# Reordering of the attention-to-FFN chain for the first three pairs on the scalar, vector and tensor engines, with the matching wait in `qt`

A Trainium2 kernel in raw Bass, reviewed for correctness before it was run.

## The reference

~~~python
import numpy as np
import jax
import jax.numpy as jnp
def _softmax(x, axis=-1):
    return jax.nn.softmax(x, axis=axis)
def _gelu(x):
    return jax.nn.gelu(x, approximate=True)
def _silu(x):
    return jax.nn.silu(x)
def _sigmoid(x):
    return jax.nn.sigmoid(x)
def _layernorm(x, axis=-1, eps=1e-05):
    m = jnp.mean(x, axis=axis, keepdims=True)
    v = jnp.var(x, axis=axis, keepdims=True)
    return (x - m) / jnp.sqrt(v + eps)
def _scatter_add(tgt, idx, src, axis=0):
    return tgt.at[idx].add(src)
def _segment_sum(src, seg, n):
    return jax.ops.segment_sum(src, seg, n)
kernel_name = 'mk_metaformer_d1_conv_nchw256_r4_5e6be4'
def setup_inputs(seed: int=0):
    np.random.seed(seed)
    _w = jnp.asarray
    def _rec_inputs():
        import jax
        import jax.numpy as jnp
        _gk = jax.random.key(seed)
        x = 7.22e-05 + 1 * jax.random.normal(jax.random.fold_in(_gk, 1), (8, 64, 16, 16), jnp.float32)
        return x
    x = _rec_inputs()
    def _L0_conv_setup():
        import jax, jax.numpy as jnp
        import numpy as np
        from jax import lax
        DIM = 8
        EPS_ATT = 1e-15
        BN_EPS = 1e-05
        def _relu_linear_att(qkv):
            B, C, H, W = qkv.shape
            n_heads = C // (3 * DIM)
            t = qkv.reshape(B, n_heads, 3 * DIM, H * W).transpose(0, 1, 3, 2)
            q = jax.nn.relu(t[..., :DIM])
            k = jax.nn.relu(t[..., DIM:2 * DIM])
            v = t[..., 2 * DIM:]
            v = jnp.concatenate([v, jnp.ones(v.shape[:-1] + (1,), v.dtype)], axis=-1)
            kv = jnp.einsum('bhnd,bhne->bhde', k, v)
            out = jnp.einsum('bhnd,bhde->bhne', q, kv)
            out = out[..., :-1] / (out[..., -1:] + EPS_ATT)
            return out.transpose(0, 1, 3, 2).reshape(B, n_heads * DIM, H, W)
        key = jax.random.key(seed)
        ks = jax.random.split(key, 6)
        s = 0.05
        x = jax.random.normal(ks[0], (8, 64, 16, 16), dtype=jnp.float32)
        w_qkv = jax.random.normal(ks[1], (192, 64), dtype=jnp.float32) * s
        w_dw = jax.random.normal(ks[2], (192, 1, 5, 5), dtype=jnp.float32) * s
        w_pw = jax.random.normal(ks[3], (24, 8, 8), dtype=jnp.float32) * s
        w_proj = jax.random.normal(ks[4], (64, 128), dtype=jnp.float32) * s
        bn_gamma = jnp.ones((64,), dtype=jnp.float32)
        bn_beta = jnp.zeros((64,), dtype=jnp.float32)
        bn_mean = jnp.zeros((64,), dtype=jnp.float32)
        bn_var = jnp.ones((64,), dtype=jnp.float32)
        return {'x': x, 'w_qkv': w_qkv, 'w_dw': w_dw, 'w_pw': w_pw, 'w_proj': w_proj, 'bn_gamma': bn_gamma, 'bn_beta': bn_beta, 'bn_mean': bn_mean, 'bn_var': bn_var}
    _L0_conv_all = _L0_conv_setup()
    _L0_conv_in = {k: v for k, v in _L0_conv_all.items() if k in ('w_qkv', 'w_dw', 'w_pw', 'w_proj', 'bn_gamma', 'bn_beta', 'bn_mean', 'bn_var')}
    del _L0_conv_all
    def _L0_ffn_setup():
        import jax, jax.numpy as jnp
        import numpy as np
        TOP_K = 2
        key = jax.random.key(seed)
        ks = jax.random.split(key, 4)
        B, L, D, H, E = (8, 1024, 64, 256, 8)
        s = 0.02
        return {'x': jax.random.normal(ks[0], (B, L, D), jnp.float32), 'Wg': jax.random.normal(ks[1], (D, E), jnp.float32) * s, 'bg': jnp.zeros((E,), jnp.float32), 'W1': jax.random.normal(ks[2], (E, D, H), jnp.float32) * s, 'b1': jnp.zeros((E, H), jnp.float32), 'W2': jax.random.normal(ks[3], (E, H, D), jnp.float32) * s, 'b2': jnp.zeros((E, D), jnp.float32)}
    _L0_ffn_all = _L0_ffn_setup()
    _L0_ffn_in = {k: v for k, v in _L0_ffn_all.items() if k in ('Wg', 'bg', 'W1', 'b1', 'W2', 'b2')}
    del _L0_ffn_all
    return {'x': x, 'L0_conv_w_qkv': _L0_conv_in['w_qkv'], 'L0_conv_w_dw': _L0_conv_in['w_dw'], 'L0_conv_w_pw': _L0_conv_in['w_pw'], 'L0_conv_w_proj': _L0_conv_in['w_proj'], 'L0_conv_bn_gamma': _L0_conv_in['bn_gamma'], 'L0_conv_bn_beta': _L0_conv_in['bn_beta'], 'L0_conv_bn_mean': _L0_conv_in['bn_mean'], 'L0_conv_bn_var': _L0_conv_in['bn_var'], 'L0_ffn_Wg': _L0_ffn_in['Wg'], 'L0_ffn_bg': _L0_ffn_in['bg'], 'L0_ffn_W1': _L0_ffn_in['W1'], 'L0_ffn_b1': _L0_ffn_in['b1'], 'L0_ffn_W2': _L0_ffn_in['W2'], 'L0_ffn_b2': _L0_ffn_in['b2']}
def reference(x, L0_conv_w_qkv, L0_conv_w_dw, L0_conv_w_pw, L0_conv_w_proj, L0_conv_bn_gamma, L0_conv_bn_beta, L0_conv_bn_mean, L0_conv_bn_var, L0_ffn_Wg, L0_ffn_bg, L0_ffn_W1, L0_ffn_b1, L0_ffn_W2, L0_ffn_b2):
    import jax
    import jax.numpy as jnp
    def _L0_conv_ref(x, w_qkv, w_dw, w_pw, w_proj, bn_gamma, bn_beta, bn_mean, bn_var):
        import jax, jax.numpy as jnp
        import numpy as np
        from jax import lax
        DIM = 8
        EPS_ATT = 1e-15
        BN_EPS = 1e-05
        def _relu_linear_att(qkv):
            B, C, H, W = qkv.shape
            n_heads = C // (3 * DIM)
            t = qkv.reshape(B, n_heads, 3 * DIM, H * W).transpose(0, 1, 3, 2)
            q = jax.nn.relu(t[..., :DIM])
            k = jax.nn.relu(t[..., DIM:2 * DIM])
            v = t[..., 2 * DIM:]
            v = jnp.concatenate([v, jnp.ones(v.shape[:-1] + (1,), v.dtype)], axis=-1)
            kv = jnp.einsum('bhnd,bhne->bhde', k, v)
            out = jnp.einsum('bhnd,bhde->bhne', q, kv)
            out = out[..., :-1] / (out[..., -1:] + EPS_ATT)
            return out.transpose(0, 1, 3, 2).reshape(B, n_heads * DIM, H, W)
        B, _, H, W = x.shape
        qkv = jnp.einsum('bchw,oc->bohw', x, w_qkv)
        C3 = qkv.shape[1]
        dw = lax.conv_general_dilated(qkv, w_dw, window_strides=(1, 1), padding=[(2, 2), (2, 2)], feature_group_count=C3, dimension_numbers=('NCHW', 'OIHW', 'NCHW'))
        G = w_pw.shape[0]
        pw = jnp.einsum('bgihw,goi->bgohw', dw.reshape(B, G, C3 // G, H, W), w_pw)
        pw = pw.reshape(B, C3, H, W)
        ms = jnp.concatenate([qkv, pw], axis=1)
        att = _relu_linear_att(ms)
        out = jnp.einsum('bchw,oc->bohw', att, w_proj)
        inv = bn_gamma / jnp.sqrt(bn_var + BN_EPS)
        out = out * inv[None, :, None, None] + (bn_beta - bn_mean * inv)[None, :, None, None]
        return out
    def _L0_ffn_ref(x, Wg, bg, W1, b1, W2, b2):
        import jax, jax.numpy as jnp
        import numpy as np
        TOP_K = 2
        B, L, D = x.shape
        E = W1.shape[0]
        xf = x.reshape(-1, D)
        gate_logits = xf @ Wg + bg
        top_w, top_i = jax.lax.top_k(gate_logits, TOP_K)
        top_w = jax.nn.softmax(top_w, axis=-1)
        w_dense = jnp.sum(jax.nn.one_hot(top_i, E, dtype=xf.dtype) * top_w[..., None], axis=1)
        out = jnp.zeros_like(xf)
        for e in range(E):
            h = jax.nn.gelu(xf @ W1[e] + b1[e], approximate=False)
            out = out + w_dense[:, e:e + 1] * (h @ W2[e] + b2[e])
        return out.reshape(B, L, D)
    def _gn(v, G=32, eps=1e-05):
        B_, C_, H_, W_ = v.shape
        g = v.reshape(B_, G, C_ // G, H_, W_)
        m = jnp.mean(g, axis=(2, 3, 4), keepdims=True)
        s = jnp.var(g, axis=(2, 3, 4), keepdims=True)
        return ((g - m) / jnp.sqrt(s + eps)).reshape(v.shape)
    def _ln_c(v, eps=1e-06):
        m = jnp.mean(v, axis=1, keepdims=True)
        s = jnp.var(v, axis=1, keepdims=True)
        return (v - m) / jnp.sqrt(s + eps)
    def _ln_t(v, eps=1e-05):
        m = jnp.mean(v, axis=-1, keepdims=True)
        s = jnp.var(v, axis=-1, keepdims=True)
        return (v - m) / jnp.sqrt(s + eps)
    def _to_tokens(v):
        B_, C_, H_, W_ = v.shape
        return v.reshape(B_, C_, H_ * W_).transpose(0, 2, 1)
    def _from_tokens(t, like):
        B_, C_, H_, W_ = like.shape
        return t.transpose(0, 2, 1).reshape(B_, C_, H_, W_)
    x = x + _L0_conv_ref(_ln_c(x), L0_conv_w_qkv, L0_conv_w_dw, L0_conv_w_pw, L0_conv_w_proj, L0_conv_bn_gamma, L0_conv_bn_beta, L0_conv_bn_mean, L0_conv_bn_var)
    t = _to_tokens(x)
    t = t + _L0_ffn_ref(_ln_t(t), L0_ffn_Wg, L0_ffn_bg, L0_ffn_W1, L0_ffn_b1, L0_ffn_W2, L0_ffn_b2)
    x = _from_tokens(t, x)
    return x
_drawn_inputs = setup_inputs
def setup_inputs(seed=0):
    import zlib
    import numpy as np
    out = dict(_drawn_inputs(seed))
    spreads = {'L0_conv_bn_gamma': (1.0, 0.6),
     'L0_conv_bn_beta': (0.0, 0.1),
     'L0_conv_bn_mean': (0.0, 0.1),
     'L0_conv_bn_var': (1.0, 0.6),
     'L0_ffn_bg': (0.0, 0.1),
     'L0_ffn_b1': (0.0, 0.674),
     'L0_ffn_b2': (0.0, 0.1)}
    factors = {'L0_conv_w_dw': 8.0, 'L0_conv_w_pw': 8.0, 'L0_ffn_W1': 3.048}
    for name, (base, spread) in spreads.items():
        noise = np.random.default_rng([zlib.crc32(name.encode()), seed]).standard_normal(out[name].shape)
        drawn = base * np.exp(spread * noise) if base else spread * noise
        out[name] = jnp.asarray(drawn.astype(out[name].dtype))
    for name, factor in factors.items():
        out[name] = (out[name] * factor).astype(out[name].dtype)
    return out
~~~

## The kernel before

This version passed the check below.

Parts that the change does not touch are left out, as marked.

~~~python
from contextlib import ExitStack
import concourse.bass as bass
from concourse import mybir
import numpy as np
F32 = mybir.dt.float32
F32R = mybir.dt.float32r
ALU = mybir.AluOpType
ACT = mybir.ActivationFunctionType
AX = mybir.AxisListType
B, C, H, W = 8, 64, 16, 16
N = H * W
G, I = 24, 8
QKV = G * I
DY = DX = 5
PAD = DY // 2
HEADS = 16
HD = HEADS * I
HH = HD // 2
KW = HH + 1
NW = HD + HEADS
E, HID, KC = 8, 256, 2
PAIRS = B // 2
PARTS = 2
OF_PART = PAIRS // PARTS
TILES = 4
PT = TILES * 128
LN_C_EPS, LN_T_EPS, BN_EPS, ATT_EPS = 1e-6, 1e-5, 1e-5, 1e-15
C_HEAD = 0
C_PAR = C_HEAD + HEADS
C_IOTA = C_PAR + 2
C_OWN = C_IOTA + E
C_BEFORE = C_OWN + 1
C_END = C_BEFORE + 1
LOW = 64
SPAN = 11
BLOCK = 4
SHIFTS = 8
LATE_SIZE = 4608
# ... lines 39 to 51 left out
def build(nc, x, w_qkv, w_dw, w_pw, w_proj, vectors, wg, w1, b1, w2, b2, consts, select, out):
    ctx = ExitStack()
    with ctx:
        def sb(name, shape, dt=F32):
            return ctx.enter_context(nc.sbuf_tensor(name, shape, dt))
        def sem(name):
            return ctx.enter_context(nc.semaphore(name))
        X = sb("X", [128, 4 * N])
        CEN = sb("CEN", [128, 128])
        IDT = sb("IDT", [128, 128])
        CST = sb("CST", [128, C_END])
        SEL = sb("SEL", [DX * I, SPAN * I])
        WD = sb("WD", [DX * I, G * DY])
        PW = sb("PW", [128, G, I])
        WQ = sb("WQ", [128, QKV])
        WQC = sb("WQC", [128, QKV])
        WARM = sb("WARM", [128, 128])
        WP = sb("WP", [128, C])
        VEC = sb("VEC", [128, 4 * C + E])
        WG = sb("WG", [128, E])
# ... lines 72 to 75 left out
        BIAS = sb("BIAS", [128, C])
        INV = sb("INV", [128, 5, C])
        EPS2 = sb("EPS2", [128, 1])
        HALF = sb("HALF", [128, TILES])
        EULER = sb("EULER", [128, 16])
        EPS1 = sb("EPS1", [128, 1])
        WPS = sb("WPS", [128, 2, C])
        WPM = sb("WPM", [128, 1])
        WGS = sb("WGS", [128, 2, E], F32R)
        WT = sb("WT", [2 * OF_PART * E, PARTS, N])
        W1H, W1L = sb("W1H", [128, E * HID], F32R), sb("W1L", [128, E * HID], F32R)
        PWQ = sb("PWQ", [128, 3, 2, I])
        RS = sb("RS", [128, SHIFTS, 2 * 3 * DY])
        BANDS = sb("BANDS", [128, 3 * 2 * DY, SHIFTS * I])
        LATE = sb("LATE", [128, LATE_SIZE])
        XP = sb("XP", [128, 4 * N])
        WY = sb("WY", [128, 4, N])
        STATS = sb("STATS", [128, 16, 6])
        VAR1 = sb("VAR1", [128, 4, 16])
        DEV1 = sb("DEV1", [128, 16])
        NWT = sb("NWT", [128, 3, 16])
        R1 = sb("R1", [128, 8, 2])
        MS = sb("MS", [128, 16, 3 * HD])
        MSQ = sb("MSQ", [128, PAIRS, 3, 8, BLOCK, I])
        HEADWISE = sb("HEADWISE", [128, 3 * 2 * 640 + 2 * 4 * 512])
        QP = HEADWISE[:, 0:3840].rearrange("p (q g s j t) -> p q g s j t", q=3, g=2, s=PAIRS, j=5)
        CV = HEADWISE[:, 3840:].rearrange("p (n r t) -> p n r t", n=2, r=4)
        XB = sb("XB", [128, 2, 16, C])
        XBM = sb("XBM", [128, 16])
        SQ2 = sb("SQ2", [128, 2, TILES, C + 1])
        KR = sb("KR", [128, PAIRS, 4, HD])
        VM = sb("VM", [128, PAIRS, 2, 4, 2, KW])
        KV = sb("KV", [128, 2, 2, NW])
        DEN = sb("DEN", [128, 2, TILES, HEADS])
        SM = sb("SM", [128, PAIRS, 2, TILES])
        XS = sb("XS", [128, PAIRS, PT], F32R)
        PLACE = sb("PLACE", [128, 16, E], mybir.dt.uint32)
        GAP = sb("GAP", [128, 5, 16])
        WDN = sb("WDN", [128, 2, PAIRS, 2, E])
# ... lines 115 to 121 left out
        HRING, IN_MS = 16, 12
        SIZE_H, SIZE_W = (HRING - IN_MS) * PT, 2 * E * N
        hidden_more = HEADWISE[:, 0:SIZE_H].rearrange("p (a b) -> p a b", b=PT)
        WB = HEADWISE[:, SIZE_H:SIZE_H + SIZE_W].rearrange("p (a b c) -> p a b c", a=2, b=E)
        X2 = HEADWISE[:, SIZE_H + SIZE_W:SIZE_H + SIZE_W + 8 * 2 * C].rearrange("p (a b c) -> p a b c", a=8, b=2)
        XC2 = HEADWISE[:, SIZE_H + SIZE_W + 8 * 2 * C:SIZE_H + SIZE_W + 12 * 2 * C].rearrange("p (a b c) -> p a b c", a=2, c=C)
        QT = late(2, 2, N)
        ATT = late(2, TILES, HD)
        ATTT = late(2, PT)
        XHL = late(2, TILES, 2, C)
        LOGITS = late(16, E)
        LARGEST = late(16, E)
        ONEHOT = late(2, 16, E)
        def hidden(n):
            slot = n % HRING
            return MS[:, :, :].rearrange("p j c -> p (j c)")[:, PT * slot:PT * slot + PT] if slot < IN_MS \
                else hidden_more[:, slot - IN_MS, :]
        WH = W1[:, 0:2 * PT].rearrange("p (k t) -> p k t", k=2)
        outs = XP[:, :].rearrange("p (s n) -> p s n", s=PAIRS)
        PAR = CST[:, C_PAR:C_PAR + 2]
        PS = ctx.enter_context(nc.psum_tensor("PS", [128, 8, 512], F32))
        SOFTMAX_PARTS = slice(0, OF_PART * TILES), slice(OF_PART * TILES, PAIRS * TILES)
        STATS_BANKS, WQC_BANK, WARM_BANK = (0, 1, 6, 2), 7, 7
        WARM_UPS, WARM_UPS_BEFORE_CONV, TILE_BANKS = 3, 1, (7, 5)
        RS_BANK = 3
        XT_BANKS = (4, 5)
        QKV_BANKS = (0, 1), (2, 6), (3, 4), (5, 7)
        TURNED_BANKS = (0, 1), (2, 6), (3, 4)
        CONV_BANKS = (5, 7, 0, 1), (6, 2, 3, 4)
        BACK_BANKS, BACK_Q_BANKS = (7, 0, 5, 4), (3, 1, 2, 3)
        CHAIN_BANK = (6, 0, 2, 4)
        H_FEW, H_MANY, FEW = (6, 7), (0, 1, 6, 7), 6
        Y_BANKS, LAST_Y_BANKS = (2, 3, 4), (2, 3, 4, 5, 6, 7, 0, 1)
        TOKEN_BANK = 5
        GATE_BANKS = 1, 4
        QUAD = 4
        WEIGHTED, ADDED_BY_POOL = 6, 4
# ... lines 159 to 173 left out
        band_p, conv_ready, cv_v, cv_s = sem("band_p"), sem("conv_ready"), sem("cv_v"), sem("cv_s")
        back_turned, q_turned, q_first, q_placed, q_added = sem("back_turned"), sem("q_turned"), sem("q_first"), sem("q_placed"), sem("q_added")
        xt_ready, xb_copied, xb_ready = sem("xt_ready"), sem("xb_copied"), sem("xb_ready")
        inv_ready, wps_ready = sem("inv_ready"), sem("wps_ready")
# ... lines 178 to 185 left out
        A_KV, A_NUM, A_ATTT, A_XT = 1, 2, 3, 4
        B_QT, B_NUM, B_PROJ = 1, 2, 3
# ... lines 188 to 208 left out
        def h_bank(n):
            return H_FEW[n % 2] if n < FEW else H_MANY[(n - FEW) % 4]
        def h_before(n):
            return max((m for m in range(n) if h_bank(m) == h_bank(n)), default=None)
# ... lines 213 to 223 left out
        def y_part(s, e):
            bank, at = (LAST_Y_BANKS[min(e, WEIGHTED)], 0) if s == PAIRS - 1 else (Y_BANKS[(E * s + e) // 2 % 3], N * (e % 2))
            return bank, at, at + N
        def band_factors(q, g):
# ... lines 228 to 232 left out
        spread = nc.dram_tensor("spread_dram", (PAIRS, 2 * E, N), F32, kind="Internal").ap()
        block = ctx.enter_context(nc.Block())
        @block.sync
        def _(sp):
# ... lines 237 to 258 left out
            def spread_weights(s):
                if s >= 2:
                    sp.wait_ge(y_read, E * (s - 1))
                parts = ((0, 1), (1, 2), (2, 4)) if s == 0 else ((0, 2), (2, 4))
                for first, last in parts:
                    for b in range(2):
# ... lines 265 to 357 left out
        def _(act):
# ... lines 359 to 415 left out
                place_own(n, 1)
            act.wait_ge(scaled_v, 8)
            act.wait_ge(scaled_s, 8)
            act.wait_ge(vec_in, 16)
            act.activation(INV[:, 1, :], VEC[:, 3 * C:4 * C], ACT.Sqrt, bias=EPS2[:, :]).then_inc(inv_ready, 1)
            for s in range(PAIRS):
                first_k(s)
            split_high()
            for s in range(PAIRS):
                first_v(s)
            take_conv(0)
            take_conv(1)
            def place_q(s):
                act.wait_ge(q_turned, s + 1)
                to, of = second_of_q(s, 0)
                act.activation(to, of, ACT.Copy).then_inc(q_placed, 1)
            def relu_qt(s):
                act.wait_ge(b_filled[s], B_QT)
                if s >= 2:
                    act.wait_ge(b_filled[s - 2], B_NUM)
                for b in range(2):
                    i = act.activation(
                        QT[:, s % 2, b, :].rearrange("p (y q r) -> p r q y", q=4, r=4),
                        PS[:, CHAIN_BANK[s] + 1, :].rearrange("p (r q b y) -> p b r q y", r=4, q=4, b=2)[:, b],
                        ACT.Relu)
                i.then_inc(b_read[s], 1)
            def copy_attt(s):
                act.wait_ge(a_filled[s], A_ATTT)
                if s >= 2:
                    act.wait_ge(b_filled[s - 2], B_PROJ)
                act.activation(ATTT[:, s % 2, :], PS[:, CHAIN_BANK[s], :], ACT.Copy).then_inc(a_read[s], 1)
            def square_xc(s):
                act.wait_ge(sq2_wanted, s + 1)
                if s >= 2:
                    act.wait_ge(v2_ready, s - 1)
                act.activation(SQ2[:, s % 2, :, 0:C], XC2[:, s % 2], ACT.Square, scale=C ** -0.5).then_inc(sq2_ready, 1)
            def copy_xs(s):
                act.wait_ge(a_filled[s], A_XT)
                act.activation(XS[:, s, :], PS[:, CHAIN_BANK[s], :], ACT.Copy).then_inc(a_read[s], 1)
            def read_tokens(s):
                act.wait_ge(turned, s + 1)
                if s % OF_PART == 0:
                    act.activation(WT[:, s // OF_PART, :], PS[0:2 * OF_PART * E, TOKEN_BANK, N:2 * N], ACT.Copy)\
                        .then_inc(wt_read, 1)
                act.activation(outs[:, s, :], PS[:, TOKEN_BANK, 0:N], ACT.Copy).then_inc(tokens_read, 1)
            def gelu(s, e):
                for k in range(KC * e, KC * e + KC):
                    n = KC * E * s + k
                    act.wait_ge(h_ready, n + 1)
                    if n >= HRING:
                        act.wait_ge(w2_done, (n - HRING) // KC + 1)
                    act.activation(hidden(n), PS[:, h_bank(n), :], ACT.Gelu, bias=B1[:, k:k + 1]).then_inc(gelu_done, 1)
            act.wait_ge(b1_in, 16)
            second_heads(1)
            place_q(0)
            place_q(1)
            relu_qt(0)
            relu_qt(1)
            place_q(2)
            place_q(3)
            copy_attt(0)
            copy_attt(1)
            square_xc(0)
            relu_qt(2)
            second_heads(3)
            square_xc(1)
            relu_qt(3)
            copy_xs(0)
            gelu(0, 0)
            copy_attt(2)
            copy_xs(1)
            gelu(0, 1)
            square_xc(2)
            copy_attt(3)
            gelu(0, 2)
            gelu(0, 3)
            gelu(0, 4)
            copy_xs(2)
            gelu(0, 5)
            square_xc(3)
            gelu(0, 6)
            read_tokens(0)
            gelu(0, 7)
            gelu(1, 0)
            copy_xs(3)
            gelu(1, 1)
            gelu(1, 2)
            read_tokens(1)
            gelu(1, 3)
            gelu(1, 4)
            gelu(1, 5)
            gelu(1, 6)
            gelu(1, 7)
            for s in (2, 3):
                read_tokens(s)
                for e in range(E):
                    gelu(s, e)
        @block.vector
        def _(dve):
            chain = [0]
            def link(i):
                chain[0] += 1
                i.then_inc(v_chain, 1)
                dve.wait_ge(v_chain, chain[0])
            def order_tokens(k):
                dve.wait_ge(x_in[k], 16)
                dve.tensor_copy(*in_token_order(k, 0, 2 - k)).then_inc(xp_v, 1)
            def statistics(k):
                for jp in (2 * k, 2 * k + 1):
                    dve.wait_ge(tokens_up, jp + 1)
                    for n in range(4):
                        i = dve.bn_stats(STATS[:, 4 * jp + n, :], PS[:, STATS_BANKS[jp], C * n:C * n + C])
                i.then_inc(stats_done, 1)
            order_tokens(0)
            order_tokens(1)
            statistics(0)
            statistics(1)
            dve.wait_ge(stats_done, 2)
            dve.tensor_tensor(VAR1[:, 0, :], STATS[:, :, 1], STATS[:, :, 4], ALU.subtract)
            link(dve.tensor_tensor(VAR1[:, 1, :], STATS[:, :, 2], STATS[:, :, 5], ALU.add))
            link(dve.scalar_tensor_tensor(out=VAR1[:, 2, :], in0=VAR1[:, 0, :], scalar=0.25, in1=VAR1[:, 0, :],
                                          op0=ALU.mult, op1=ALU.mult))
            dve.scalar_tensor_tensor(out=VAR1[:, 3, :], in0=VAR1[:, 1, :], scalar=1.0 / C, in1=VAR1[:, 2, :],
                                     op0=ALU.mult, op1=ALU.add).then_inc(var_ready, 1)
            dve.wait_ge(var_ready, 1)
            dve.wait_ge(dev1_ready, 1)
            link(dve.reciprocal(NWT[:, 0, :], DEV1[:, :]))
            link(dve.scalar_tensor_tensor(out=NWT[:, 1, :], in0=VAR1[:, 3, :], scalar=LN_C_EPS, in1=NWT[:, 0, :],
                                          op0=ALU.add, op1=ALU.mult))
# ... lines 545 to 572 left out
            def second_q(s):
                dve.wait_ge(q_placed, s + 1)
                to, of = second_of_q(s, 1)
                dve.tensor_tensor(to, of, to, ALU.add).then_inc(q_added, 1)
            def normalisation():
                dve.wait_ge(inv_ready, 1)
# ... lines 579 to 617 left out
            def read_kv(s):
                dve.wait_ge(a_filled[s], A_KV)
                if s >= 2:
                    dve.wait_ge(b_filled[s - 2], B_NUM)
                kv = PS[:, CHAIN_BANK[s], 0:2 * KW].rearrange("p (b v) -> p b v", b=2)
                own = CST[:, C_HEAD:C_HEAD + HEADS].unsqueeze(1)
                for half in range(2):
                    rows, heads = slice(HH * half, HH * half + HH), slice(8 * half, 8 * half + 8)
                    dve.tensor_tensor(KV[rows, s % 2, :, rows].rearrange("p b (h v) -> p b h v", v=I),
                                      kv[rows, :, 0:HH].rearrange("p b (h v) -> p b h v", v=I),
                                      own[rows, :, heads].unsqueeze(3).broadcast_to([HH, 2, 8, I]), ALU.mult)
                dve.tensor_tensor(KV[:, s % 2, :, HD:NW], kv[:, :, HH:KW].broadcast_to([128, 2, HEADS]),
                                  own.broadcast_to([128, 2, HEADS]), ALU.mult).then_inc(a_read[s], 1)
            def quotients_of(s):
# ... lines 632 to 648 left out
            def projected(s):
                return PS[:, CHAIN_BANK[s] + 1, :].rearrange("p (t k c) -> p k t c", t=TILES, k=2)
            def centre(s):
                dve.wait_ge(b_filled[s], B_PROJ)
                if s >= 2:
# ... lines 654 to 722 left out
            def combine(s, ep):
# ... lines 724 to 726 left out
                elif s == 2:
                    dve.wait_ge(wb_in[0][ep // 2 * 2], 64)
                else:
                    dve.wait_ge(wb_in[1][ep // 2 * 2], 32 * (s // 2 + 1))
                if s >= 1 and ep == 0:
# ... lines 732 to 737 left out
                def add_up(e):
                    dve.wait_ge(y_read, E * s + e + 1)
                    i = dve.tensor_tensor(outs[:, s, :], outs[:, s, :], WY[:, e % 4, :], ALU.add)
                    if e == E - 1:
                        i.then_inc(out_ready, 1)
                    else:
                        link(i)
                dve.wait_ge(w2_done, E * s + 2 * ep + 2)
                weigh(2 * ep)
                weigh(2 * ep + 1)
                add_up(2 * ep)
                add_up(2 * ep + 1)
            def weigh_hidden(e):
                dve.wait_ge(wh_in, 32)
                for k in range(KC):
                    n = KC * (E * (PAIRS - 1) + e) + k
                    dve.wait_ge(gelu_done, n + 1)
                    i = dve.tensor_tensor(hidden(n), hidden(n), WH[:, e - WEIGHTED, :], ALU.mult)
                i.then_inc(weighted, 1)
            def add_biases():
                s = PAIRS - 1
                dve.wait_ge(tokens_read, PAIRS)
                for first in (0, 2):
                    dve.wait_ge(wb_in[s % 2][first], 32 * (s // 2 + 1))
                for e in range(WEIGHTED, E):
                    i = dve.scalar_tensor_tensor(out=outs[:, s, :], in0=WB[:, s % 2, e, :], scalar=B2[:, e:e + 1],
                                                 in1=outs[:, s, :], op0=ALU.mult, op1=ALU.add)
                    if e == E - 1:
                        i.then_inc(biased, 1)
                    else:
                        link(i)
            def weigh_last(e):
                s = PAIRS - 1
                dve.wait_ge(w2_done, E * s + e + 1)
                if e == 0:
                    dve.wait_ge(out_ready, s)
                if e >= 4:
                    dve.wait_ge(added, e - 3)
                bank, at, end = y_part(s, e)
                dve.scalar_tensor_tensor(out=WY[:, e % 4, :], in0=PS[:, bank, at:end],
                                         scalar=B2[:, e:e + 1], in1=WB[:, s % 2, e, :], op0=ALU.add, op1=ALU.mult)\
                    .then_inc(y_read, 1)
            def finish():
                s = PAIRS - 1
                dve.wait_ge(added, ADDED_BY_POOL)
                for e in range(ADDED_BY_POOL, WEIGHTED):
                    dve.wait_ge(y_read, E * s + e + 1)
                    link(dve.tensor_tensor(outs[:, s, :], outs[:, s, :], WY[:, e % 4, :], ALU.add))
                dve.wait_ge(w2_done, E * PAIRS)
                bank, at, end = y_part(s, WEIGHTED)
                dve.tensor_tensor(outs[:, s, :], PS[:, bank, at:end], outs[:, s, :], ALU.add).then_inc(out_ready, 1)
            second_heads(0)
            second_q(0)
            second_heads(2)
            second_q(1)
            read_kv(0)
            read_kv(1)
            reciprocals(0)
            divide(0)
            second_q(2)
            second_q(3)
            reciprocals(1)
            divide(1)
            dve.wait_ge(xb_ready, 2)
            centre(0)
            whole(0)
            variance(0)
            read_kv(2)
            centre(1)
            scale(0)
            low(0)
            reciprocals(2)
            variance(1)
            divide(2)
            read_kv(3)
            scale(1)
            whole(1)
            low(1)
            reciprocals(3)
            divide(3)
            whole(2)
            centre(2)
            read_gates(0)
            variance(2)
            gaps(0)
            scale(2)
            low(2)
            whole(3)
            centre(3)
            places(0)
            softmax(0)
            variance(3)
            scale(3)
            low(3)
            read_gates(1)
            gaps(1)
            places(1)
            dve.wait_ge(b2_in, 32)
            combine(0, 0)
            combine(0, 1)
            softmax(1)
            for n in range(2, (PAIRS - 1) * E // 2):
                combine(*divmod(n, E // 2))
            add_biases()
            weigh_hidden(WEIGHTED)
            weigh_last(0)
            weigh_hidden(WEIGHTED + 1)
            for e in range(1, WEIGHTED):
                weigh_last(e)
            finish()
        @block.tensor
        def _(pe):
            def mm(bank, cols, lhsT, rhs, start, stop, parts=128):
                return pe.matmul(PS[0:parts, bank, cols[0]:cols[1]], lhsT, rhs, start=start, stop=stop)
            pe.wait_ge(warm_set, 1)
            def warm_up(count, bank):
                for _ in range(count):
                    mm(bank, (0, 128), WARM[:, :], WARM[:, :], True, True)
            def warm_up_tiles(height, columns):
                for row in range(128 // height):
                    for col in range(4):
                        strip = slice(height * row, height * row + height)
                        pe.matmul(PS[32 * col:32 * col + 32, TILE_BANKS[row % 2], 0:columns], WARM[strip, 0:32],
                                  WARM[strip, 0:128] if columns == 128 else
                                  WARM[strip, :].unsqueeze(1).broadcast_to([height, columns // 128, 128]),
                                  start=True, stop=True)
            warm_up(WARM_UPS, WARM_BANK)
            warm_up_tiles(64, 512)
            def turn_tokens(k):
                pe.wait_ge(xp_v, k + 1)
                for j in range(4 * k, 4 * k + 4):
                    if j % 4 == 2 - k:
                        pe.wait_ge(xp_p, k + 1)
# ... lines 871 to 896 left out
            def qkv(jp):
                for j in (2 * jp, 2 * jp + 1):
                    for h in (0, 1) if j % 2 == 0 else (1, 0):
                        rows = slice(C * h, C * h + C)
                        i = mm(QKV_BANKS[jp][h], (QKV * (j % 2), QKV * (j % 2) + QKV),
# ... lines 902 to 935 left out
            def turn_back_q(s):
# ... lines 937 to 939 left out
                if s == 3:
                    pe.wait_ge(q_added, 1)
                for r in range(4):
                    i = pe.transpose(PS[:, BACK_Q_BANKS[s], :].rearrange("p (x k r o) -> p r k x o", x=4, k=4, r=4)[:, r],
                                     CV[:, 1, r, 128 * s:128 * s + 128], IDT[:, :])
                i.then_inc(q_turned, 1)
            LINES = (PAD, 0, 1, 3, 4)
# ... lines 947 to 955 left out
            def conv_vk():
                taps = [(after, dy) for dy in LINES for after in (0, 1)]
                pe.wait_ge(band_p, 4)
                pe.wait_ge(qp_v, 1)
                for r in range(3):
                    tap(0, r, 0, 2, 0, *taps[0], True, False)
                pe.wait_ge(qp_v, 2)
                tap(0, 3, 0, 2, 0, *taps[0], True, False)
                for c, m in ((1, 0), (0, 1), (1, 1), (0, 2)):
                    for r in range(4):
                        tap(0, r, c, 2, c, *taps[m], m == 0, False)
                pe.wait_ge(qp_v, 4)
                for m in (0, 1):
                    for c in (2, 3):
                        for r in range(4):
                            tap(0, r, c, 1, c - 2, *taps[m], m == 0, False)
                for m in range(2, len(taps)):
                    for c in range(1 if m == 2 else 0, 4):
                        for r in range(4):
                            i = tap(0, r, c, 2 - c // 2, c % 2, *taps[m], False, m == len(taps) - 1)
                            if c == 3 and m == len(taps) - 1:
                                i.then_inc(conv_ready, 1)
            def conv_q():
                pe.wait_ge(band_p, 6)
                pe.wait_ge(qp_v, 6)
                for m, dy in enumerate(LINES):
                    for c in range(4):
                        for r in range(4):
                            i = tap(1, r, c, 0, c % 2, c // 2, dy, m == 0, m == DY - 1)
                            if c == 3 and m == DY - 1:
                                i.then_inc(conv_ready, 1)
            pe.wait_ge(scaled_v, 4)
            pe.wait_ge(scaled_s, 4)
            turn_heads(0, (0, 2), False)
            turn_heads(1, (0, 2), False)
            pe.wait_ge(scaled_v, 8)
            pe.wait_ge(scaled_s, 8)
            turn_heads(0, (1, 3), True)
            turn_heads(1, (1, 3), True)
            turn_heads(2, range(PAIRS), True)
            warm_up(WARM_UPS_BEFORE_CONV, TILE_BANKS[1])
            conv_vk()
            conv_q()
            def kv(s):
                pe.wait_ge(k_first, PAIRS)
                pe.wait_ge(v_first, 2 * PAIRS)
                pe.wait_ge(ones_set, 1)
                if s in (0, 2):
                    pe.wait_ge(second_by_v, s // 2 + 1)
                else:
                    pe.wait_ge(second_by_s, s // 2 + 1)
                if s >= 2:
                    pe.wait_ge(q_added, PAIRS)
                for r in range(4):
                    for half in (0, 1) if r % 2 == 0 else (1, 0):
                        rows = slice(HH * half, HH * half + HH)
                        i = pe.matmul(PS[rows, CHAIN_BANK[s], 0:2 * KW], KR[:, s, r, rows],
                                      VM[:, s, half, r].rearrange("p b v -> p (b v)"), start=r == 0, stop=r == 3)
                i.then_inc(a_filled[s], 1)
            def qt(s):
                pe.wait_ge(q_first, 2 * PAIRS)
                pe.wait_ge(q_added, s + 1)
                for r in range(4):
                    i = pe.transpose(PS[:, CHAIN_BANK[s] + 1, 128 * r:128 * r + 128], MS[:, 4 * s + r, 0:HD], IDT[:, :])
                i.then_inc(b_filled[s], 1)
            def num(s):
                pe.wait_ge(a_read[s], A_KV)
                pe.wait_ge(b_read[s], B_QT)
                for t in range(TILES):
                    i = mm(CHAIN_BANK[s] + t // 2, (NW * (t % 2), NW * (t % 2) + NW),
                           QT[:, s % 2, t // 2, 128 * (t % 2):128 * (t % 2) + 128], KV[:, s % 2, t // 2, :], True, True)
                    if t == 1:
                        i.then_inc(a_filled[s], 1)
                i.then_inc(b_filled[s], 1)
            def attt(s):
                pe.wait_ge(a_read[s], A_NUM)
                pe.wait_ge(b_read[s], B_NUM)
                for t in range(TILES):
                    i = pe.transpose(PS[:, CHAIN_BANK[s], 128 * t:128 * t + 128], ATT[:, s % 2, t, :], IDT[:, :])
                i.then_inc(a_filled[s], 1)
            def proj(s):
                pe.wait_ge(a_read[s], A_ATTT)
                pe.wait_ge(wps_ready, 1)
                for t in range(TILES):
                    i = mm(CHAIN_BANK[s] + 1, (128 * t, 128 * t + 128), ATTT[:, s % 2, 128 * t:128 * t + 128],
                           WPS[:, :, :].rearrange("p k c -> p (k c)"), True, True)
                i.then_inc(b_filled[s], 1)
            def xt(s):
                pe.wait_ge(xh_ready, s + 1)
                for t in range(TILES):
                    i = pe.transpose(PS[:, CHAIN_BANK[s], 128 * t:128 * t + 128],
                                     XHL[:, s % 2, t].rearrange("p k c -> p (k c)"), IDT[:, :])
                i.then_inc(a_filled[s], 1)
            def gate(part):
                pairs = range(OF_PART * part, OF_PART * (part + 1))
                for s in pairs:
                    pe.wait_ge(a_read[s], A_XT)
                pe.wait_ge(w_low, 3)
                if part == 0:
                    pe.wait_ge(b_read[1], B_PROJ)
                for s in pairs:
                    for t in range(TILES):
                        at = 2 * E * (TILES * (s - pairs[0]) + t)
                        i = mm(GATE_BANKS[part], (at, at + 2 * E), XS[:, s, 128 * t:128 * t + 128],
                               WGS[:, :, :].rearrange("p k e -> p (k e)"), True, True)
                i.then_inc(gate_ready, 1)
            def tokens(s):
                if s == 0:
                    pe.wait_ge(b_read[PAIRS - 1], B_PROJ)
                else:
                    pe.wait_ge(tokens_read, s)
                if s % OF_PART == 0:
                    pe.wait_ge(wdn_ready, 2 * (s // OF_PART) + 2)
                    for half in range(2):
                        pe.transpose(PS[0:2 * OF_PART * E, TOKEN_BANK, N + 128 * half:N + 128 * half + 128],
                                     WDN[:, half, s:s + OF_PART].rearrange("p s b e -> p (s b e)"), IDT[:, :])
                for half in range(2):
                    i = pe.transpose(PS[:, TOKEN_BANK, 128 * half:128 * half + 128],
                                     X2[:, 2 * s + half].rearrange("p b c -> p (b c)"), IDT[:, :])
                i.then_inc(turned, 1)
            def first_layer(s, e):
                pe.wait_ge(a_read[s], A_XT)
                if s == e == 0:
                    pe.wait_ge(b_read[0], B_PROJ)
                    pe.wait_ge(w_low, 3)
                for k in range(KC * e, KC * e + KC):
                    n = KC * E * s + k
                    if h_bank(n) == GATE_BANKS[0] and n < 2 * FEW:
                        pe.wait_ge(gate_read, 1)
                    if h_before(n) is not None:
                        pe.wait_ge(gelu_done, h_before(n) + 1)
                    elif h_bank(n) == 0:
                        pe.wait_ge(a_read[1], A_XT)
                    for m, w in enumerate((W1H, W1L)):
                        i = mm(h_bank(n), (0, PT), w[:, 128 * k:128 * k + 128], XS[:, s, :], m == 0, m == 1)
                    i.then_inc(h_ready, 1)
            def second_layer(s, e):
                pe.wait_ge(gelu_done, KC * (E * s + e) + KC)
                bank, at, end = y_part(s, e)
                if s == PAIRS - 1:
                    if bank in Y_BANKS:
                        pe.wait_ge(y_read, E * s - 4 + 2 * Y_BANKS.index(bank))
                    elif bank == TOKEN_BANK:
                        pe.wait_ge(tokens_read, PAIRS)
                    else:
                        pe.wait_ge(gelu_done, KC * E * PAIRS - 4 + LAST_Y_BANKS.index(bank) - 4 + 1)
                elif E * s + e >= 6:
                    pe.wait_ge(y_read, E * s + 2 * (e // 2) - 4)
                elif e >= 4:
                    pe.wait_ge(gate_read, 2)
                else:
                    pe.wait_ge(a_read[2], A_XT)
                    pe.wait_ge(b_read[2], B_PROJ)
                if s == e == 0:
                    pe.wait_ge(w2_in, 16)
                begins, ends = True, True
                if s == PAIRS - 1 and e >= WEIGHTED:
                    pe.wait_ge(weighted, e - WEIGHTED + 1)
                    begins, ends = e == WEIGHTED, e == E - 1
                for k, b in ((0, 0), (0, 1), (1, 1), (1, 0)):
                    i = pe.matmul(PS[C * b:C * b + C, bank, at:end],
                                  W2[:, KC * e + k, :], hidden(KC * (E * s + e) + k)[:, N * b:N * b + N],
                                  start=begins and k == 0, stop=ends and k == KC - 1)
                i.then_inc(w2_done, 1)
            turn_back(0)
            turn_back(1)
            turn_back(2)
            turn_back_q(0)
            turn_back_q(1)
            kv(0)
            qt(0)
            kv(1)
            qt(1)
            num(0)
            turn_back_q(2)
            turn_back_q(3)
            turn_back(3)
            num(1)
            attt(0)
            kv(2)
            proj(0)
            attt(1)
            qt(2)
            proj(1)
            num(2)
            qt(3)
            xt(0)
            kv(3)
            first_layer(0, 0)
            attt(2)
            num(3)
            first_layer(0, 1)
            xt(1)
            proj(2)
            gate(0)
            attt(3)
            first_layer(0, 2)
            first_layer(0, 3)
            proj(3)
            first_layer(0, 4)
            first_layer(0, 5)
            xt(2)
            first_layer(0, 6)
            for e in range(QUAD):
                second_layer(0, e)
            tokens(0)
            first_layer(0, 7)
            first_layer(1, 0)
            xt(3)
            first_layer(1, 1)
            gate(1)
            first_layer(1, 2)
            tokens(1)
            first_layer(1, 3)
            first_layer(1, 4)
            for e in range(QUAD, E):
                second_layer(0, e)
            first_layer(1, 5)
            first_layer(1, 6)
            first_layer(1, 7)
            for e in range(QUAD):
                second_layer(1, e)
            for s in (2, 3):
                tokens(s)
                for e in range(QUAD):
                    first_layer(s, e)
                for e in range(QUAD, E):
                    second_layer(s - 1, e)
                for e in range(QUAD, E):
                    first_layer(s, e)
                if s == 2:
                    for e in range(QUAD):
                        second_layer(s, e)
            for e in range(E):
                second_layer(PAIRS - 1, e)
def kernel(x, L0_conv_w_qkv, L0_conv_w_dw, L0_conv_w_pw, L0_conv_w_proj, L0_conv_bn_gamma, L0_conv_bn_beta,
           L0_conv_bn_mean, L0_conv_bn_var, L0_ffn_Wg, L0_ffn_bg, L0_ffn_W1, L0_ffn_b1, L0_ffn_W2, L0_ffn_b2):
    import concourse.bacc as bacc
    from concourse.bass_utils import run_bass_kernel_spmd
    def a(v):
        return np.asarray(v)
    consts, select = constants()
    w_dw = a(L0_conv_w_dw).reshape(G, I, DY, DX).transpose(3, 1, 0, 2).reshape(DX * I, G * DY)
    arrays = {
# ... lines 1200 to 1216 left out
    args = [nc.dram_tensor(k, v.shape, mybir.dt.from_np(v.dtype), kind="ExternalInput").ap() for k, v in arrays.items()]
    args.append(nc.dram_tensor("out_0_dram", (B, C, H, W), F32, kind="ExternalOutput").ap())
# ... lines 1219 to 1222 left out
~~~

## The change

The change shortens the critical path between attention and the first FFN layer. The query transpose of pair 2 and its ReLU copy run earlier, and `kv(2)` moves behind `attt(1)`. Pair 0 finishes its normalisation (`scale(0)`, `low(0)`) before the vector engine takes up `centre(1)`, and `copy_xs(0)` is issued sooner so that `first_layer(0, 0)` can start. Because `qt(2)` now runs ahead of `kv(2)`, it takes over the wait for all four query additions.

~~~diff
--- before.py
+++ after.py
@@ -473,15 +473,15 @@
             relu_qt(1)
             place_q(2)
             place_q(3)
             copy_attt(0)
+            relu_qt(2)
+            square_xc(0)
             copy_attt(1)
-            square_xc(0)
-            relu_qt(2)
             second_heads(3)
+            copy_xs(0)
             square_xc(1)
             relu_qt(3)
-            copy_xs(0)
             gelu(0, 0)
             copy_attt(2)
             copy_xs(1)
             gelu(0, 1)
@@ -802,11 +802,11 @@
             centre(0)
             whole(0)
             variance(0)
             read_kv(2)
-            centre(1)
             scale(0)
             low(0)
+            centre(1)
             reciprocals(2)
             variance(1)
             divide(2)
             read_kv(3)
@@ -1013,9 +1013,9 @@
                                       VM[:, s, half, r].rearrange("p b v -> p (b v)"), start=r == 0, stop=r == 3)
                 i.then_inc(a_filled[s], 1)
             def qt(s):
                 pe.wait_ge(q_first, 2 * PAIRS)
-                pe.wait_ge(q_added, s + 1)
+                pe.wait_ge(q_added, s + 1 if s < 2 else PAIRS)
                 for r in range(4):
                     i = pe.transpose(PS[:, CHAIN_BANK[s] + 1, 128 * r:128 * r + 128], MS[:, 4 * s + r, 0:HD], IDT[:, :])
                 i.then_inc(b_filled[s], 1)
             def num(s):
@@ -1131,12 +1131,12 @@
             turn_back_q(3)
             turn_back(3)
             num(1)
             attt(0)
-            kv(2)
+            qt(2)
             proj(0)
             attt(1)
-            qt(2)
+            kv(2)
             proj(1)
             num(2)
             qt(3)
             xt(0)
~~~

## The check

The check is the build for the chip, then a run in the instruction-level simulator with its race detector on. The run must end, and the outputs must be finite and agree with the reference within bounds. The ways it can end:

A. it passes
B. a data race: two accesses to the same memory (SBUF, PSUM or DRAM) that nothing orders, a PSUM bank conflict among them
C. a semaphore race: a wait that different increments can meet, or an increment or clear that is not ordered with a wait and can change what the wait sees
D. deadlock or hang: instructions wait on each other for ever, whether the build finds the cycle, the simulator stops, or the run times out
E. NaN or inf turns up in an output or on the way
F. wrong values: finite, but they differ from the reference by more than the check allows
G. a read of memory that was never written or still holds another tile's data, or an access out of bounds
H. the build refuses the kernel: no space, an operand or instruction that the hardware rules do not allow, or a check of the builder such as low-precision accumulation
I. the chip stops the program with an error

## The review, before the run

The arithmetic, shapes and dtypes are untouched. What can break is PSUM bank reuse, double-buffered slots and a cycle among three in-order queues.

**Bank 3, `qt(2)`.** This place deserves the least trust.
- `CHAIN_BANK[2] + 1` is 3, and `BACK_Q_BANKS = (3, 1, 2, 3)` puts `turn_back_q(3)` there too. That result is read by `place_q(3)` on ACT and by `second_q(3)` on DVE.
- The old `qt(2)` waited only for `q_added` 3 and was covered by the 4 that `kv(2)` awaited before it. With `qt(2)` first, 3 would leave `second_q(3)` reading bank 3 during the transpose. The Trainium skill's PSUM page says such an overlap is an error, not a stall.
- The new line waits for `PAIRS` = 4. `second_q(3)` makes the fourth increment after waiting for `q_placed` 4, so both readers are finished.
- The data in `MS[:, 8..11, 0:HD]` needs the first halves, which the wait for `q_first` 8 includes, and `q_added` 3, and both are covered.

**Bank 2, `kv(2)`.** It keeps `q_added` 4 and `second_by_v` 2. The instructions that now precede it write banks 7 (`proj(0)`), 0 (`attt(1)`) and 3 (`qt(2)`). None of them needed the other waits of `kv(2)`. `qt(3)` in bank 5 still follows `kv(2)`, so `second_heads(2)` is still finished before it.

**Slots of two.**
- `relu_qt(2)` rewrites QT slot 0 after `b_filled[0]` reaches `B_NUM`.
- `read_kv(2)` has the same wait for KV slot 0.
- `num(2)` follows `attt(0)` on PE, so the wait of `divide(2)` for it protects ATT slot 0.
- ATTT and SQ2 slots 0 and 1 are separate for these pairs.
- The late buffers add up to 4 × 1024 + 512 = 4608 = `LATE_SIZE`, with no overlap among them.
- XC2 and X2 overlay `CV[:, 1]`. `proj(0)`, which `centre(0)` awaits, still follows `turn_back_q(3)`.
- `gelu(0, 0)` overwrites MS only after `first_layer(0, 0)`, which PE issues after `qt(3)`.

**Deadlock trace.**
1. `attt(0)` needs `divide(0)`. `qt(2)` needs `second_q(3)`, whose own wait is for `place_q(3)`; `place_q(3)` precedes every moved ACT item.
2. `copy_attt(0)` releases `proj(0)`. `relu_qt(2)` has `qt(2)` and `num(0)` behind it.
3. `square_xc(0)` needs pair 0 centred. DVE gets there through `divide(1)` and `proj(0)`, and nothing on that path needs `copy_attt(1)`.
4. `copy_attt(1)` releases `proj(1)`. `kv(2)` is ahead of it and needs no new ACT work, so `read_kv(2)` proceeds.
5. `scale(0)` and `low(0)` release `xt(0)`, after `num(2)` (from `read_kv(2)` and `relu_qt(2)`) and `qt(3)`.
6. `copy_xs(0)` needs `xt(0)`, which no longer waits behind `centre(1)` on DVE. `square_xc(1)` then meets `centre(1)`, and `variance(1)` continues.
7. `second_heads(3)` precedes `copy_xs(0)` and releases `kv(3)`. `relu_qt(3)` releases `num(3)` after `attt(2)`. The rest keeps its old order.

**Semaphore counts.** Per pair, `a_read` still goes `read_kv`, numerators, `copy_attt`, `copy_xs`, and `b_read` still begins with `relu_qt`. Each step is gated by the matching `*_filled` count, so no wait is met by a different increment. `link` numbers follow program order on DVE and adapt to the new order.

**DVE neighbours.** `scale(0)` now has only `read_kv(2)` between it and `variance(0)`. `variance(3)` directly followed by `scale(3)` already existed and passed, so the helpers very likely carry that wait. `whole(1)` still follows `centre(1)`. `low(0)` loses its ordering after `proj(1)`, which reads only ATTT and WPS.

**Residual doubt.** The bodies of `scale`, `low`, `variance` and the GpSimd program are not shown. A GpSimd step that needs `centre(1)` before serving `scale(0)` would hang, but pair order makes that unlikely.

Chances: A 90%, B 4%, C 1%, D 3%, E 0.4%, F 0.6%, G 0.5%, H 0.3%, I 0.2%.

Forecast: A.

## The result

The version passed the check.

## An earlier try

An earlier version of this change failed with a data race:

~~~text
PsumBankConflict: PSUM bank conflict (core 0): PE WRITE(PS) and the earlier Activation READ(PS) both use PSUM bank 3, partitions 0-31, and nothing orders them: the earlier instruction is Activation instruction #53 and engine PE is only synchronized with Activation instructions through #52. Two engines may not access one 2048-byte PSUM bank within the same 32-partition quadrant at the same time, reads included and whether or not their bytes overlap (here partitions 0-127 on Activation and 0-127 on PE): the bank is one single-ported RAM per partition and the hardware does not arbitrate. On trn2 the NEFF runs to completion and NRT reports TRAINIUM_NC_ERROR_TYPE_PSUM_COLLISION (NRT_EXEC_COMPLETED_WITH_ERR, code 1004), a colliding read can return corrupted data and a colliding Activation or DVE write is mostly dropped; measured for every pairing of a PE write, an Activation read or write and a DVE read or write in one block, clean across quadrants and across banks. Order the two with a semaphore wait, or put them on different banks. (neuron-cc's scheduler fences such pairs, in a pass concourse does not run; Tile serializes the accesses to each PSUM bank.)
[cut]
~~~

From that version to this one:

~~~diff
--- before.py
+++ after.py
@@ -1008,19 +1008,19 @@
                     pe.wait_ge(q_added, PAIRS)
                 for r in range(4):
                     for half in (0, 1) if r % 2 == 0 else (1, 0):
                         rows = slice(HH * half, HH * half + HH)
                         i = pe.matmul(PS[rows, CHAIN_BANK[s], 0:2 * KW], KR[:, s, r, rows],
                                       VM[:, s, half, r].rearrange("p b v -> p (b v)"), start=r == 0, stop=r == 3)
                 i.then_inc(a_filled[s], 1)
             def qt(s):
                 pe.wait_ge(q_first, 2 * PAIRS)
-                pe.wait_ge(q_added, s + 1)
+                pe.wait_ge(q_added, s + 1 if s < 2 else PAIRS)
                 for r in range(4):
                     i = pe.transpose(PS[:, CHAIN_BANK[s] + 1, 128 * r:128 * r + 128], MS[:, 4 * s + r, 0:HD], IDT[:, :])
                 i.then_inc(b_filled[s], 1)
             def num(s):
                 pe.wait_ge(a_read[s], A_KV)
                 pe.wait_ge(b_read[s], B_QT)
                 for t in range(TILES):
                     i = mm(CHAIN_BANK[s] + t // 2, (NW * (t % 2), NW * (t % 2) + NW),
                            QT[:, s % 2, t // 2, 128 * (t % 2):128 * (t % 2) + 128], KV[:, s % 2, t // 2, :], True, True)
~~~

## Which parts matter

Each of these was run through the same check:

- the change without its part at lines 477 to 483 (from `copy_attt(1)`) of the kernel before: passed the check
- the change without its part at lines 806 to 809 (from `centre(1)`) of the kernel before: passed the check
- the change without its part at lines 1017 to 1017 (from `pe.wait_ge(q_added, s + 1)`) of the kernel before: failed with a data race ("PsumBankConflict: PSUM bank conflict (core 0): PE WRITE(PS) and the earlier Activation READ(PS) both use PSUM bank 3, partitions 0-31, and nothing orders them: the earlier instruction is Activation instruction #53 and engine PE is only synchronized with Activation instructions through #52. Two engines may not access one 2048-byte PSUM bank within the same 32-partition quadrant at the same time, reads included and whether or not their bytes overlap (here partitions 0-127 on Activation and 0-127 on PE): the bank is one single-ported RAM per partition and t")

## Why

The riskiest place is PSUM bank 3 under `qt(2)`. `CHAIN_BANK = (6, 0, 2, 4)` puts that transpose in bank 3, and `BACK_Q_BANKS = (3, 1, 2, 3)` puts the output of `turn_back_q(3)` there too. `place_q(3)` on ACT waits for `q_turned` 4. `second_q(3)` on DVE waits for `q_placed` 4 and makes the fourth increment of `q_added`.

Before the change, `qt(2)` asked only for `q_added` 3. It was still safe, because `kv(2)` ran ahead of it on PE and carries `if s >= 2: pe.wait_ge(q_added, PAIRS)`. Moving `qt(2)` ahead of `kv(2)` removed that cover.

The line `pe.wait_ge(q_added, s + 1 if s < 2 else PAIRS)` restores it. It differs from the old wait only at s = 2, where 3 becomes 4. For s = 0, 1 and 3 the value stays 1, 2 and 4.

The small slip here is to keep `s + 1`. The earlier try and the change without this line, which by the printed diffs are the same code, both failed with the conflict between `PE WRITE(PS)` and `Activation READ(PS)` on bank 3. The wording "only synchronized with Activation instructions through #52" fits. `q_added` 3 proves that `place_q(2)` is finished, and `place_q(3)` is the next call on ACT. The body of `second_of_q` is not shown, so naming #53 as the read in `place_q(3)` is an inference.

The longer wait closes no cycle. On PE, `turn_back_q(3)` stands before `qt(2)`. On ACT, `place_q(3)` stands before every moved call. On DVE, `second_q(3)` stands before `reciprocals(1)`, and what precedes it needs, as far as the shown code goes, nothing later on PE than `turn_back_q(2)`, for `second_q(2)`. A slip that would hang, not run: put `relu_qt(2)` before `place_q(3)` on ACT. `relu_qt(2)` would wait for `qt(2)`, which waits for `second_q(3)`, which waits for `place_q(3)` behind `relu_qt(2)`.

The early `relu_qt(2)` writes QT slot 0, which pair 0 used. `act.wait_ge(b_filled[s - 2], B_NUM)` holds it until `num(0)` has read that slot. Without that wait, the order would rest on PE's queue and on the waits that lead to `qt(2)`; that is not run.

The early `copy_xs(0)` must stay behind the ACT calls that `xt(0)` waits for in PE's order, `copy_attt(1)` among them, and it does. On PE, `proj(1)` stands before `xt(0)`, and `proj(1)` waits for `copy_attt(1)` through `pe.wait_ge(a_read[s], A_ATTT)`. Moving `copy_xs(0)` ahead of `copy_attt(1)` would close a cycle: `copy_xs(0)` would wait for `xt(0)`, which is queued behind `proj(1)`. That is not run.

On DVE, `centre(1)` moves behind `scale(0)` and `low(0)`. The shown wait in `centre` is for `B_PROJ` of its own pair, and `read_kv(2)` keeps its place before both.

The ACT part and the DVE part were each left out alone, and each version passed. They do not depend on each other for correctness; the PE order does depend on the wait in `qt`.

The evidence leaves some things open. The PE reordering was never left out by itself. The bodies of `scale`, `low` and `variance` and the GpSimd program are not shown, so their internal ordering rests on the passing runs. No run printed here gives a time, so the gain is not shown.

## On a chip

The pass covers the orderings that the simulator and its race detector model; whether the new order is faster on a chip, and whether the numbers there agree, is left open, since nothing shown was run on hardware. The Trainium skill's PSUM page says the hardware does not arbitrate accesses to one bank and quadrant, so on a chip bank 3 depends on the same `q_added` wait.

## The review in hindsight

The deciding step was right: "The old `qt(2)` waited only for `q_added` 3 and was covered by the 4 that `kv(2)` awaited before it." It found the order that the swap on PE took away and checked that the edited line gave it back. The earlier try and the run without that line confirm the first half, and the pass of this version agrees with the second.

One detail was too narrow. The review wrote that "3 would leave `second_q(3)` reading bank 3 during the transpose", which names only the DVE reader. The tool reported the Activation reader. The code shows why that one is also exposed: `q_added` 3 proves that `place_q(2)` and `second_q(2)` are done but not `place_q(3)`, which may still be reading. The review had listed both readers in the bullet before, and the forecast did not depend on which clashes first.

The deadlock trace over the three queues agrees with the pass. The runs without the ACT part and without the DVE part show in addition that neither reordering is needed for the other to be safe.

## What to carry to other kernels

When two calls on one in-order engine are swapped, list the waits that the call formerly in front carried, and ask which of them the other call relied on without stating it. Each such wait must then be made by the call that now runs first or by something ordered before it. For a PSUM bank used in turn by several stages, find the last reader on every engine and check that the awaited count proves all of them finished: here a count one too low was a bank conflict. Then check that the raised count can be reached by work that stands earlier in every queue.
